# A change to a kernel

A Trainium2 kernel in Tile for eight cores. Each change is traced through the code before it is run; then its result is given, and at the end why.

## The inputs

From the reference program:

~~~python
kernel_name = 'mk_adaln_d1_jaxref_r8_e23f24'
_drawn_inputs = setup_float32
def setup_float32(seed: int=0):
    np.random.seed(seed)
    _w = jnp.asarray
    def _L0_attn_setup():
        import jax, jax.numpy as jnp
        import numpy as np
        HIDDEN = 128
        B, S = (8, 256)
        key = jax.random.key(0)
        k_in, k_w, k_b = jax.random.split(key, 3)
        inputs = jax.random.normal(k_in, (B, S, HIDDEN), dtype=jnp.float32)
        Wq = jax.random.normal(k_w, (HIDDEN, HIDDEN), dtype=jnp.float32) / np.sqrt(HIDDEN)
        bq = jax.random.normal(k_b, (HIDDEN,), dtype=jnp.float32) * 0.01
        return {'inputs': inputs, 'Wq': Wq, 'bq': bq}
    _L0_attn_in = _L0_attn_setup()
    def _L0_ffn_setup():
        import jax, jax.numpy as jnp
        import numpy as np
        B, S, H, FFN, E = (2, 256, 128, 512, 8)
        key = jax.random.key(0)
        k0, k1, k2, k3 = jax.random.split(key, 4)
        return {'hidden_states': jax.random.normal(k0, (B, S, H), dtype=jnp.float32), 'Wr': jax.random.normal(k1, (H, E), dtype=jnp.float32) * 0.02, 'br': jnp.zeros((E,), dtype=jnp.float32), 'W1': jax.random.normal(k2, (E, H, FFN), dtype=jnp.float32) * 0.02, 'W2': jax.random.normal(k3, (E, FFN, H), dtype=jnp.float32) * 0.02}
    _L0_ffn_in = _L0_ffn_setup()
    _L0_c = _w((lambda *s: np.random.randn(*s).astype(np.float32) * 0.05)(16, 128))
    _L0_wmod = _w((lambda *s: np.random.randn(*s).astype(np.float32) * 0.05)(128, 6 * 128) * 128 ** (-0.5))
    _d = {'L0_attn_inputs': _L0_attn_in['inputs'], 'L0_attn_Wq': _L0_attn_in['Wq'], 'L0_attn_bq': _L0_attn_in['bq'], 'L0_ffn_Wr': _L0_ffn_in['Wr'], 'L0_ffn_br': _L0_ffn_in['br'], 'L0_ffn_W1': _L0_ffn_in['W1'], 'L0_ffn_W2': _L0_ffn_in['W2'], 'L0_c': _L0_c, 'L0_wmod': _L0_wmod}
    _x0 = _d['L0_attn_inputs']
    _d['L0_attn_inputs'] = jax.random.normal(jax.random.fold_in(jax.random.key(0), 1), (16, 512, 128), dtype=_x0.dtype)
    del _x0
    return _d
def setup_float32(seed=0):
    import zlib
    import numpy as np
    out = dict(_drawn_inputs(seed))
    spreads = {'L0_ffn_br': (0.0, 0.8)}
    factors = {'L0_attn_bq': 8.0, 'L0_ffn_Wr': 8.0, 'L0_ffn_W1': 7.475, 'L0_ffn_W2': 7.415}
    for name, (base, spread) in spreads.items():
        noise = np.random.default_rng([zlib.crc32(name.encode()), seed]).standard_normal(out[name].shape)
        drawn = base * np.exp(spread * noise) if base else spread * noise
        out[name] = jnp.asarray(drawn.astype(out[name].dtype))
    for name, factor in factors.items():
        out[name] = (out[name] * factor).astype(out[name].dtype)
    return out
def setup_inputs():
    return {k: jnp.asarray(v).astype(jnp.bfloat16) for k, v in setup_float32(0).items()}
~~~

## The kernel

This version passes the check below.

~~~python
from concourse import mybir, bass
from concourse.bass import RemoteDMATransfer, Dst
from concourse.libnrt import get_dma_mask_from_physical, logical_to_physical_core_id, PhysicalAddress
from concourse.masks import make_identity
BF=mybir.dt.bfloat16; F32=mybir.dt.float32; F16=mybir.dt.float16; I32=mybir.dt.int32
A=mybir.ActivationFunctionType; ALU=mybir.AluOpType; AX=mybir.AxisListType
ET=mybir.EngineType
NW = 15
NS = NW * 64
def input_shard_spec():
    return {"L0_attn_inputs": (("core_a", "core_b", "hbm"), None, None), "L0_c": (("core_a", "core_b", "hbm"), None)}
def kernel(tc, ins, outs):
    nc = tc.nc
    V, S, T, G = nc.vector, nc.scalar, nc.tensor, nc.gpsimd
    x, c, wmod = ins["L0_attn_inputs"], ins["L0_c"], ins["L0_wmod"]
    Wq, bq, Wr, br = ins["L0_attn_Wq"], ins["L0_attn_bq"], ins["L0_ffn_Wr"], ins["L0_ffn_br"]
    W1, W2 = ins["L0_ffn_W1"], ins["L0_ffn_W2"]
    with tc.sbuf_pool(name="const", bufs=1) as cp, tc.sbuf_pool(name="work", bufs=2) as wp, \
            tc.psum_pool(name="pbig", bufs=3) as pb, tc.psum_pool(name="psm", bufs=2) as ps:
        xa = cp.tile([128, 2, 4, 128], BF, name="xa")
        nc.sync.dma_start(out=xa[:], in_=x[:, :, :].flatten().rearrange("(b p j h) -> p b j h", b=2, p=128, h=128))
        rows = cp.tile([3, 128], BF, name="rows")
        nc.scalar.dma_start(out=rows[0:2, :], in_=c[:, :])
        nc.scalar.dma_start(out=rows[2:3, :], in_=bq[:].rearrange("(a h) -> a h", a=1))
        wm = cp.tile([128, 768], BF, name="wm")
        nc.scalar.dma_start(out=wm[:], in_=wmod[:, :])
        wq = cp.tile([128, 128], BF, name="wq")
        nc.sync.dma_start(out=wq[:], in_=Wq[:, :])
        wr = cp.tile([128, 8], BF, name="wr")
        nc.sync.dma_start(out=wr[:], in_=Wr[:, :])
        brt = cp.tile([1, 8], BF, name="brt")
        nc.sync.dma_start(out=brt[:], in_=br[:].rearrange("(a h) -> a h", a=1))
        w1 = cp.tile([128, 8, 512], BF, name="w1")
        nc.sync.dma_start(out=w1[:], in_=W1[:, :, :].rearrange("e h f -> h e f"))
        w2 = cp.tile([128, 8, 512], BF, name="w2")
        nc.sync.dma_start(out=w2[:], in_=W2[:, :, :].rearrange("e (p c) h -> p e (c h)", p=128))
        idf = cp.tile([128, 128], F32, name="idf")
        make_identity(nc, idf[:])
        idb = cp.tile([128, 128], BF, name="idb")
        V.tensor_copy(idb[:], idf[:])
        id16 = cp.tile([128, 128], F16, name="id16")
        V.tensor_copy(id16[:], idf[:])
        onesf = cp.tile([128, 128], F32, name="onesf")
        V.memset(onesf[:], 1.0)
        onesb = cp.tile([128, 128], BF, name="onesb")
        V.memset(onesb[:], 1.0)
        ub = cp.tile([128, 128], BF, name="ub")
        G.affine_select(out=ub[:], in_=onesb[:], pattern=[[1, 128]], compare_op=ALU.is_gt, fill=0.0, base=0, channel_multiplier=-1)
        iof = cp.tile([128, NS], F16, name="iof")
        G.iota(iof[:], pattern=[[1, NS]], base=0, channel_multiplier=0, allow_small_or_imprecise_dtypes=True)
        slc = cp.tile([128, 8], F32, name="slc")
        G.iota(slc[:], pattern=[[128, 8]], base=0, channel_multiplier=1, allow_small_or_imprecise_dtypes=True)
        eo = cp.tile([128, 8], F32, name="eo")
        G.iota(eo[:], pattern=[[64, 8]], base=0, channel_multiplier=0, allow_small_or_imprecise_dtypes=True)
        eo2 = cp.tile([128, 8], F32, name="eo2")
        G.iota(eo2[:], pattern=[[-64, 8]], base=448, channel_multiplier=0, allow_small_or_imprecise_dtypes=True)
        mi = cp.tile([1, 7, 8], F32, name="mi")
        G.iota(mi[:], pattern=[[1, 7], [0, 8]], base=0, channel_multiplier=0, allow_small_or_imprecise_dtypes=True)
        rst = cp.tile([128, 4, 8], F32, name="rst")
        V.memset(rst[:], 1.0)
        V.memset(rst[:, :, 0:1], 0.0)
        ptr = ps.tile([128, 512], BF, name="sm")
        T.transpose(ptr[:, 0:3], rows[:], idb[0:3, 0:3])
        T.transpose(ptr[:, 128:256], wq[:], idb[:])
        cT = cp.tile([128, 4], F32, name="cT")
        V.tensor_copy(cT[:, 0:3], ptr[:, 0:3])
        wqT = cp.tile([128, 128], F32, name="wqT")
        S.copy(wqT[:], ptr[:, 128:256])
        bqc = cT[:, 2:3]
        th = cp.tile([128, 2], F32, name="th")
        S.activation(th[:], cT[:, 0:2], A.Tanh, scale=0.5)
        V.tensor_scalar(out=th[:], in0=th[:], scalar1=0.5, scalar2=0.5, op0=ALU.mult, op1=ALU.add)
        V.tensor_tensor(out=th[:], in0=th[:], in1=cT[:, 0:2], op=ALU.mult)
        sil = cp.tile([128, 4], BF, name="sil")
        V.tensor_copy(sil[:, 0:2], th[:])
        V.tensor_tensor(out=sil[:, 2:4], in0=th[:], in1=sil[:, 0:2], op=ALU.subtract)
        pm = ps.tile([128, 512], F32, name="sm")
        for i in (0, 1, 2, 5, 4, 3):
            T.matmul(pm[:, i * 4:i * 4 + 4], wm[:, i * 128:(i + 1) * 128], sil[:], start=True, stop=True)
        mod = cp.tile([128, 6, 2], F32, name="mod")
        modl = cp.tile([128, 6, 4], F32, name="modl")
        V.tensor_copy(modl[:].rearrange("p a b -> p (a b)"), pm[:, 0:24])
        V.tensor_tensor(out=mod[:], in0=modl[:, :, 0:2], in1=modl[:, :, 2:4], op=ALU.add)
        V.tensor_scalar(out=mod[:, 1:5:3, :], in0=mod[:, 1:5:3, :], scalar1=1.0, scalar2=None, op0=ALU.add)
        sg = cp.tile([128, 2, 2], F32, name="sg")
        gg = cp.tile([128, 2, 2], F32, name="gg")
        gs = mod[:, 2:6:3, :]
        V.tensor_scalar(out=sg[:], in0=gs, scalar1=0.0, scalar2=2.0, op0=ALU.is_ge, op1=ALU.mult)
        V.tensor_scalar(out=gg[:], in0=gs, scalar1=-1.0, scalar2=0.25, op0=ALU.mult, op1=ALU.max)
        V.tensor_tensor(out=gg[:], in0=gs, in1=gg[:], op=ALU.max)
        V.scalar_tensor_tensor(out=gs, in0=sg[:], scalar=-1.0, in1=gg[:], op0=ALU.add, op1=ALU.mult)
        M = lambda i, b: mod[:, i, b:b + 1]
        MB = lambda i, n: mod[:, i, :].rearrange("p (b o) -> p b o", o=1).to_broadcast([128, 2, n])
        def rsqrt(v, y, n):
            t = wp.tile([128, 8], I32, name="rt")
            V.tensor_single_scalar(out=t[:, 0:n], in_=v.bitcast(I32), scalar=1, op=ALU.logical_shift_right)
            V.tensor_scalar(out=y.bitcast(I32), in0=t[:, 0:n], scalar1=-1, scalar2=0x5f3759df, op0=ALU.mult, op1=ALU.add)
            q = wp.tile([128, 8], F32, name="rq")
            for _ in range(2):
                V.tensor_tensor(out=q[:, 0:n], in0=y, in1=y, op=ALU.mult)
                V.scalar_tensor_tensor(out=q[:, 0:n], in0=q[:, 0:n], scalar=-0.5, in1=v, op0=ALU.mult, op1=ALU.mult)
                V.scalar_tensor_tensor(out=y, in0=q[:, 0:n], scalar=1.5, in1=y, op0=ALU.add, op1=ALU.mult)
        st = cp.tile([128, 8, 6], F32, name="st")
        mv = cp.tile([128, 8, 2], F32, name="mv")
        for k in range(8):
            V.bn_stats(out=st[:, k, :], in_=xa[:, k // 4, k % 4, :])
            V.bn_aggr(out=mv[:, k, :], in_=st[:, k, :])
        v1 = cp.tile([128, 8], F32, name="v1")
        rs1 = cp.tile([128, 8], F32, name="rs1")
        V.tensor_scalar(out=v1[:], in0=mv[:, :, 1], scalar1=1e-5, scalar2=None, op0=ALU.add)
        rsqrt(v1[:], rs1[:], 8)
        n1 = cp.tile([128, 8, 128], BF, name="n1")
        for k in range(8):
            V.tensor_scalar(out=n1[:, k, :], in0=xa[:, k // 4, k % 4, :], scalar1=mv[:, k, 0:1], scalar2=rs1[:, k:k + 1], op0=ALU.subtract, op1=ALU.mult)
        dga = cp.tile([128, 2, 128], BF, name="dga")
        for b in range(2):
            V.tensor_scalar(out=dga[:, b, :], in0=idb[:], scalar1=M(2, b), scalar2=None, op0=ALU.mult)
        R = cp.tile([128, 2, 18], F32, name="R")
        sums = cp.tile([128, 2, 35], F32, name="sums")
        gaw = cp.tile([128, 2, 9], F32, name="gaw")
        V.memset(R[:, :, 8:9], 1.0)
        V.tensor_tensor(out=R[:, :, 0:8], in0=wr[:].rearrange("p (o e) -> p o e", o=1).to_broadcast([128, 2, 8]), in1=MB(4, 8), op=ALU.mult)
        V.tensor_tensor(out=gaw[:], in0=R[:, :, 0:9], in1=MB(2, 9), op=ALU.mult)
        pg = ps.tile([128, 512], F32, name="sm")
        T.matmul(pg[:, 0:18], wqT[:], gaw[:].rearrange("p b e -> p (b e)"), start=True, stop=True)
        gpre = pg[:, 0:18].rearrange("p (b e) -> p b e", b=2)
        V.tensor_tensor(out=R[:, :, 9:18], in0=gpre, in1=MB(1, 9), op=ALU.mult)
        V.tensor_copy(sums[:, :, 0:18], R[:])
        V.tensor_tensor(out=sums[:, :, 18:27], in0=gpre, in1=MB(0, 9), op=ALU.mult)
        V.scalar_tensor_tensor(out=sums[:, :, 18:27], in0=gaw[:], scalar=bqc, in1=sums[:, :, 18:27], op0=ALU.mult, op1=ALU.add)
        V.tensor_tensor(out=sums[:, :, 27:35], in0=wr[:].rearrange("p (o e) -> p o e", o=1).to_broadcast([128, 2, 8]), in1=MB(3, 8), op=ALU.mult)
        V.tensor_tensor(out=sums[0:1, :, 27:35], in0=sums[0:1, :, 27:35], in1=brt[:].rearrange("p (o e) -> p o e", o=1).to_broadcast([1, 2, 8]), op=ALU.add)
        V.tensor_scalar(out=sums[:, :, 0:8], in0=sums[:, :, 0:8], scalar1=-1.0 / 128, scalar2=None, op0=ALU.mult)
        Rh = cp.tile([128, 2, 2, 18], BF, name="Rh")
        V.tensor_copy(Rh[:, 0], R[:])
        V.tensor_tensor(out=Rh[:, 1], in0=R[:], in1=Rh[:, 0], op=ALU.subtract)
        gbb = cp.tile([128, 2], BF, name="gbb")
        V.tensor_copy(gbb[:], mod[:, 5, :])
        T.matmul(pg[:, 64:134], onesf[:], sums[:].rearrange("p b e -> p (b e)"), start=True, stop=True)
        for b in range(2):
            T.matmul(pg[:, 256 + b * 128:384 + b * 128], gbb[:, b:b + 1].to_broadcast([128, 128]), idb[:], start=True, stop=True)
        rb = cp.tile([128, 2, 35], F32, name="rb")
        V.tensor_copy(rb[:].rearrange("p b e -> p (b e)"), pg[:, 64:134])
        gbr = cp.tile([128, 2, 128], F32, name="gbr")
        S.copy(gbr[:].rearrange("p a h -> p (a h)"), pg[:, 256:512])
        RB = lambda b, lo, hi: rb[:, b, lo:hi].rearrange("p (o e) -> p o e", o=1).to_broadcast([128, 4, hi - lo])
        CB = lambda ap, n: ap.rearrange("p (j o) -> p j o", o=1).to_broadcast([128, 4, n])
        mine = cp.tile([128, 2, 512], BF, name="mine")
        gath = cp.tile([128, 2, 8, 512], BF, name="gath")
        scale = 128 ** -0.5
        w1v = w1[:].rearrange("p e (f c) -> p e c f", c=4)
        w2v = w2[:].rearrange("p e (c h) -> p e c h", c=4)
        def batch(b):
            xT = wp.tile([128, 512], BF, name="xT")
            px = ps.tile([128, 512], BF, name="sm")
            for j in range(4):
                T.transpose(px[:, j * 128:(j + 1) * 128], xa[:, b, j, :], idb[:])
            S.copy(xT[:], px[:])
            pt = ps.tile([128, 512], BF, name="sm")
            for j in range(4):
                T.transpose(pt[:, j * 128:(j + 1) * 128], n1[:, b * 4 + j, :], idb[:])
            hT = wp.tile([128, 512], BF, name="hT")
            S.activation(hT[:], pt[:], A.Identity, scale=M(1, b), bias=M(0, b))
            pq = ps.tile([128, 512], F32, name="sm")
            T.matmul(pq[:], wq[:], hT[:], start=True, stop=True)
            QT = wp.tile([128, 512], BF, name="QT")
            S.activation(QT[:], pq[:], A.Identity, bias=bqc)
            sT = [pb.tile([128, 2, 512], F32, name="big") for _ in range(2)]
            mx = wp.tile([128, 4], BF, name="mx")
            for j in range(4):
                T.matmul(sT[j // 2][:, j % 2, :], QT[:, j * 128:(j + 1) * 128], QT[:], start=True, stop=True)
            vx = wp.tile([128, 4, 147], BF, name="vx")
            pv = ps.tile([128, 512], F32, name="sm")
            for j in range(4):
                T.matmul(pv[:, j * 128:(j + 1) * 128], QT[:, j * 128:(j + 1) * 128], dga[:, b, :], start=True, stop=True)
            S.copy(vx[:, :, 0:128], pv[:].rearrange("p (j h) -> p j h", j=4))
            G.memset(vx[:, :, 146:147], 1.0)
            for h in range(2):
                V.tensor_reduce(out=mx[:, h * 2:h * 2 + 2], in_=sT[h][:], op=ALU.max, axis=AX.X, negate=True)
            yield
            pr = ps.tile([128, 512], F32, name="sm")
            prv = pr[:, 0:72].rearrange("p (j e) -> p j e", j=4)
            for j in range(4):
                for k in range(2):
                    T.matmul(prv[:, j, :], xT[:, j * 128:(j + 1) * 128], Rh[:, k, b, :], start=(k == 0), stop=(k == 1))
            Lk = wp.tile([128, 4, 9], F32, name="Lk")
            V.tensor_tensor(out=Lk[:], in0=prv[:, :, 0:9], in1=RB(b, 18, 27), op=ALU.add)
            vw = wp.tile([128, 4, 9], F32, name="vw")
            V.tensor_tensor(out=vw[:], in0=RB(b, 9, 18), in1=CB(mv[:, b * 4:b * 4 + 4, 0], 9), op=ALU.mult)
            V.tensor_tensor(out=vw[:], in0=prv[:, :, 9:18], in1=vw[:], op=ALU.subtract)
            V.tensor_tensor(out=vw[:], in0=vw[:], in1=CB(rs1[:, b * 4:b * 4 + 4], 9), op=ALU.mult)
            V.tensor_copy(vx[:, :, 128:137], vw[:])
            V.tensor_tensor(out=vx[:, :, 137:146], in0=vw[:], in1=vx[:, :, 128:137], op=ALU.subtract)
            for j in range(4):
                for q in range(4):
                    T.matmul(sT[j // 2][:, j % 2, q * 128:(q + 1) * 128], mx[:, q:q + 1].to_broadcast([128, 128]), idb[:], start=False, stop=True, skip_group_check=True)
            PT = wp.tile([128, 4, 512], BF, name="PT")
            for h in range(2):
                S.activation(PT[:, 2 * h:2 * h + 2, :], sT[h][:], A.Exp, scale=scale)
            po = pb.tile([128, 2, 512], F32, name="big")
            pov = po[:].rearrange("p a (c n) -> p (a c) n", c=2)
            for j in range(4):
                for k in range(4):
                    T.matmul(pov[:, j, 0:147], PT[:, k, j * 128:(j + 1) * 128], vx[:, k, :], start=(k == 0), stop=(k == 3))
            yield
            dn = wp.tile([128, 4], F32, name="dn")
            V.reciprocal(out=dn[:], in_=pov[:, :, 146])
            x2 = wp.tile([128, 4, 128], BF, name="x2")
            st2 = wp.tile([128, 4, 6], F32, name="st2")
            mv2 = wp.tile([128, 4, 2], F32, name="mv2")
            for j in range(4):
                V.scalar_tensor_tensor(out=x2[:, j, :], in0=pov[:, j, 0:128], scalar=dn[:, j:j + 1], in1=xa[:, b, j, :], op0=ALU.mult, op1=ALU.add)
                V.bn_stats(out=st2[:, j, :], in_=x2[:, j, :])
                V.bn_aggr(out=mv2[:, j, :], in_=st2[:, j, :])
            lg = wp.tile([128, 4, 9], F32, name="lg")
            ah = wp.tile([128, 4, 9], F32, name="ah")
            V.tensor_copy(ah[:], pov[:, :, 128:137])
            V.tensor_tensor(out=lg[:], in0=ah[:], in1=pov[:, :, 137:146], op=ALU.add)
            V.tensor_tensor(out=lg[:], in0=lg[:], in1=CB(dn[:], 9), op=ALU.mult)
            V.tensor_tensor(out=lg[:], in0=lg[:], in1=Lk[:], op=ALU.add)
            u9 = wp.tile([128, 4, 8], F32, name="u9")
            V.tensor_tensor(out=u9[:], in0=RB(b, 0, 8), in1=lg[:, :, 8:9].to_broadcast([128, 4, 8]), op=ALU.mult)
            l8 = wp.tile([128, 4, 8], F32, name="l8")
            V.tensor_tensor(out=l8[:], in0=lg[:, :, 0:8], in1=u9[:], op=ALU.add)
            v2 = wp.tile([128, 4], F32, name="v2")
            rs2 = wp.tile([128, 4], F32, name="rs2")
            V.tensor_scalar(out=v2[:], in0=mv2[:, :, 1], scalar1=1e-5, scalar2=None, op0=ALU.add)
            rsqrt(v2[:], rs2[:], 4)
            V.tensor_tensor(out=l8[:], in0=l8[:], in1=CB(rs2[:], 8), op=ALU.mult)
            V.tensor_tensor(out=l8[:], in0=l8[:], in1=RB(b, 27, 35), op=ALU.add)
            lm = wp.tile([128, 4], F32, name="lm")
            V.tensor_reduce(out=lm[:], in_=l8[:], op=ALU.max, axis=AX.X)
            eq = wp.tile([128, 4, 8], F32, name="eq")
            inc = wp.tile([128, 4, 8], F32, name="inc")
            mk = wp.tile([128, 4, 8], BF, name="mk")
            fl = lambda t: t[:].rearrange("p j e -> p (j e)")
            V.tensor_tensor(out=eq[:], in0=l8[:], in1=CB(lm[:], 8), op=ALU.is_equal)
            V.tensor_tensor_scan(out=fl(inc), data0=fl(rst), data1=fl(eq), initial=0.0, op0=ALU.mult, op1=ALU.add)
            V.scalar_tensor_tensor(out=mk[:], in0=inc[:], scalar=1.0, in1=eq[:], op0=ALU.is_equal, op1=ALU.mult)
            mp = wp.tile([128, 4], F32, name="mp")
            S.activation(mp[:], lm[:], A.Tanh, scale=0.5)
            yield
            pk = ps.tile([128, 512], F32, name="sm")
            pkv = pk[:, 0:32].rearrange("p (j e) -> p j e", j=4)
            for j in range(4):
                T.matmul(pk[:, 32:40], onesb[:], mk[:, j, :], start=(j == 0), stop=(j == 3))
            T.matmul(pk[:, 0:32], ub[:], fl(mk), start=True, stop=False)
            for j in range(3):
                n = 3 - j
                T.matmul(pkv[:, j + 1:4, :], onesb[:], mk[:, j:j + 1, :].to_broadcast([128, n, 8]), start=False, stop=(j == 2))
            ni = wp.tile([128, 8], I32, name="ni")
            V.tensor_scalar(out=ni[:], in0=pk[:, 32:40], scalar1=63.0, scalar2=None, op0=ALU.add)
            V.tensor_single_scalar(out=ni[:], in_=ni[:], scalar=6, op=ALU.logical_shift_right)
            nov = wp.tile([128, 8], F32, name="nov")
            V.tensor_scalar(out=nov[:], in0=ni[:], scalar1=-1.0, scalar2=0.0, op0=ALU.add, op1=ALU.max)
            oi = wp.tile([128, 8], F32, name="oi")
            V.tensor_tensor_scan(out=oi[:], data0=onesf[:, 0:8], data1=nov[:], initial=0.0, op0=ALU.mult, op1=ALU.add)
            ec = wp.tile([1, 7, 8], F32, name="ec")
            V.tensor_tensor(out=ec[:], in0=oi[0:1, :].rearrange("p (o e) -> p o e", o=1).to_broadcast([1, 7, 8]), in1=mi[:], op=ALU.is_le)
            es = wp.tile([1, 7], F32, name="es")
            V.tensor_reduce(out=es[:], in_=ec[:], op=ALU.add, axis=AX.X)
            ei = wp.tile([1, 7], I32, name="ei")
            V.tensor_scalar(out=ei[:], in0=es[:], scalar1=7.0, scalar2=None, op0=ALU.min)
            _, ev = nc.values_load_multi_w_load_instructions(ei[0:1, 0:7], engines=[ET.SP], min_val=0, max_val=7, skip_runtime_bounds_check_because="clamped on device")
            s1 = wp.tile([128, 7, 512], BF, name="s1")
            s2 = wp.tile([128, 7, 512], BF, name="s2")
            for m in range(7):
                nc.sync.dma_start(out=s1[:, m, :], in_=W1[bass.ds(ev[m], 1), :, :].rearrange("e h f -> h (e f)"))
                nc.sync.dma_start(out=s2[:, m, :], in_=W2[bass.ds(ev[m], 1), :, :].rearrange("e (p c) h -> p (e c h)", p=128))
            cE = wp.tile([128, 8], F32, name="cE")
            V.tensor_tensor(out=cE[:], in0=oi[:], in1=nov[:], op=ALU.subtract)
            V.scalar_tensor_tensor(out=cE[:], in0=cE[:], scalar=64.0, in1=eo2[:], op0=ALU.mult, op1=ALU.add)
            B8 = lambda t: t[:].rearrange("p (o e) -> p o e", o=1).to_broadcast([128, 4, 8])
            dd = wp.tile([128, 4, 8], F32, name="dd")
            V.scalar_tensor_tensor(out=dd[:], in0=pkv, scalar=64.0, in1=B8(cE), op0=ALU.is_ge, op1=ALU.mult)
            V.tensor_tensor(out=dd[:], in0=dd[:], in1=pkv, op=ALU.add)
            V.tensor_tensor(out=dd[:], in0=dd[:], in1=B8(eo), op=ALU.add)
            V.tensor_tensor(out=dd[:], in0=dd[:], in1=mk[:], op=ALU.mult)
            de = wp.tile([128, 4], F32, name="de")
            V.tensor_reduce(out=de[:], in_=dd[:], op=ALU.add, axis=AX.X)
            d16 = wp.tile([128, 4], F16, name="d16")
            V.tensor_copy(d16[:], de[:])
            n2 = wp.tile([128, 4, 128], BF, name="n2")
            pe = wp.tile([128, 4, NS], BF, name="pe")
            for j in range(4):
                V.tensor_scalar(out=n2[:, j, :], in0=x2[:, j, :], scalar1=mv2[:, j, 0:1], scalar2=rs2[:, j:j + 1], op0=ALU.subtract, op1=ALU.mult)
                V.tensor_scalar(out=pe[:, j, :], in0=iof[:], scalar1=de[:, j:j + 1], scalar2=None, op0=ALU.is_equal)
            V.tensor_scalar(out=mp[:], in0=mp[:], scalar1=0.5, scalar2=0.5, op0=ALU.mult, op1=ALU.add)
            pd = ps.tile([128, 512], F32, name="sm")
            for j in range(4):
                T.matmul(pd[:, j * 128:(j + 1) * 128], d16[:, j:j + 1].to_broadcast([128, 128]), id16[:], start=True, stop=True)
            dr = wp.tile([128, 512], F16, name="dr")
            S.copy(dr[:], pd[:])
            pX = pb.tile([128, 2, 512], F32, name="big")
            for h, w in ((0, 512), (1, NS - 512)):
                for j in range(4):
                    T.matmul(pX[:, h, 0:w], n2[:, j, :], pe[:, j, h * 512:h * 512 + w], start=(j == 0), stop=(j == 3))
            xs = wp.tile([128, NS], BF, name="xs")
            S.activation(xs[:, 0:NS], pX[:].rearrange("p a n -> p (a n)")[:, 0:NS], A.Identity, scale=M(4, b), bias=M(3, b))
            q = wp.tile([128, 8, 512], BF, name="q")
            for w in range(8):
                V.tensor_scalar(out=q[:, w, :], in0=dr[:], scalar1=slc[:, w:w + 1], scalar2=None, op0=ALU.is_equal)
            yield
            s1v = s1[:].rearrange("p e (f c) -> p e c f", c=4)
            s2v = s2[:].rearrange("p e (c h) -> p e c h", c=4)
            py = pb.tile([128, 2, 512], F32, name="big")
            for g in range(4):
                p1 = pb.tile([128, 4, 4, 64], F32, name="big")
                nwin = min(4, NW - g * 4)
                for i in range(nwin):
                    w = g * 4 + i
                    for k in range(4):
                        lw = w1v[:, w, k, :] if w < 8 else s1v[:, w - 8, k, :]
                        T.matmul(p1[:, i, k, :], lw, xs[:, w * 64:w * 64 + 64], start=True, stop=True)
                gl = wp.tile([128, 4, 4, 64], BF, name="gl")
                S.activation(gl[:, 0:nwin], p1[:, 0:nwin], A.Gelu)
                for i2 in range(2):
                    blk = g * 2 + i2
                    for k in range(4):
                        for i3 in range(2):
                            i = min(i2 * 2 + i3, nwin - 1)
                            w = g * 4 + i
                            rw = w2v[:, w, k, :] if w < 8 else s2v[:, w - 8, k, :]
                            T.matmul(py[i3 * 64:i3 * 64 + 64, blk // 4, (blk % 4) * 128:(blk % 4) * 128 + 128], gl[:, i, k, :], rw, start=(k == 0), stop=(k == 3))
            Y = wp.tile([128, 8, 128], BF, name="Y")
            for h in range(2):
                V.tensor_tensor(out=Y[:, h * 4:h * 4 + 4, :], in0=py[:, h, :].rearrange("p (j h) -> p j h", j=4), in1=gbr[:, b:b + 1, :].to_broadcast([128, 4, 128]), op=ALU.mult)
            yield
            pf = ps.tile([128, 512], F32, name="sm")
            for j in range(4):
                for w in range(8):
                    T.matmul(pf[:, j * 128:(j + 1) * 128], q[:, w, j * 128:(j + 1) * 128], Y[:, w, :], start=(w == 0), stop=(w == 7))
            for j in range(4):
                V.scalar_tensor_tensor(out=mine[:, b, j * 128:(j + 1) * 128], in0=pf[:, j * 128:(j + 1) * 128], scalar=mp[:, j:j + 1], in1=x2[:, j, :], op0=ALU.mult, op1=ALU.add)
        B = [batch(0), batch(1)]
        for b in (0, 1, 0, 1, 0, 1, 0, 1, 0, 1, 0, 1):
            next(B[b], None)
        ov = outs[0][:].flatten().rearrange("(r b p f) -> p r b f", r=8, b=2, p=128)
        with tc.collective(replica_groups=[list(range(8))], shared_outs=[gath[:]], sems=2) as cc:
            for b in range(2):
                for arm in tc.SwitchCoreId([ET.Pool, ET.SP], n=512):
                    rank = arm.logical % 8
                    base = arm.logical - rank
                    def ph(r): return logical_to_physical_core_id((base + r) % 128, arm.node_id_4, trn_type="TRN2")
                    p0 = ph(0)
                    dpa = PhysicalAddress.from_phys(p0)
                    mask = get_dma_mask_from_physical(arm.pa.phys, p0)
                    cc.remote_dma_fused([RemoteDMATransfer(dma_engine_mask=mask, src=mine[:, b, :], dsts=[Dst(gath[:, b, rank, :], rid=dpa.rid, pnc=dpa.pnc, write_sem=cc.sems[b].sem)])])
                    if rank == 0:
                        tot = sum(bin(get_dma_mask_from_physical(ph(r), p0)).count("1") for r in range(8))
                        cc.wait_inc(cc.sems[b], tot, acquire=[gath[:, b]])
                        nc.sync.dma_start(out=ov[:, :, b, :], in_=gath[:, b])
~~~

## The check

Each version is built for the chip and then run in the instruction-level simulator with its race detector on. The run must end, and the outputs must be finite and agree with the reference within bounds. A version can fail by a data race, a semaphore race, a deadlock, NaN or inf, wrong values, a read of memory that it has not written, or a refusal by the build. The simulator fills memory that was never written with NaN and refuses most reads of bytes that still belong to an earlier tile. Tile gives a tile its slot at its first write; tiles of one tag take their slots in the order in which the code first writes them, while other ready work may be reordered; a deadlock over slots is found when the kernel is built. The race detector takes semaphore waits and drains, with what follows from them, as order. Queue order serves between TensorE's matmuls and transposes, except in the row-tile case below; on another engine it does not order a compute instruction's write after an earlier compute instruction's read, whatever the distance. It also counts as data races, when nothing orders them, two engines on one PSUM bank and 32-partition quadrant, reads included; two matmuls from different row tiles of one tiling mode into one bank and quadrant; and two Pool instructions in which different Q7 cores both read or both write the same 16 partitions, the cores being counted from each operand's start partition. A wait on an engine's compute instruction covers its earlier compute instructions. Most reads of SBUF or PSUM bytes last written under another tensor's name are refused, padding included.

## Change 1, to the kernel above

~~~diff
--- before.py
+++ after.py
@@ -1,7 +1,6 @@
 from concourse import mybir, bass
 from concourse.bass import RemoteDMATransfer, Dst
 from concourse.libnrt import get_dma_mask_from_physical, logical_to_physical_core_id, PhysicalAddress
-from concourse.masks import make_identity
 BF=mybir.dt.bfloat16; F32=mybir.dt.float32; F16=mybir.dt.float16; I32=mybir.dt.int32
 A=mybir.ActivationFunctionType; ALU=mybir.AluOpType; AX=mybir.AxisListType
 ET=mybir.EngineType
@@ -34,18 +33,22 @@
         nc.sync.dma_start(out=w1[:], in_=W1[:, :, :].rearrange("e h f -> h e f"))
         w2 = cp.tile([128, 8, 512], BF, name="w2")
         nc.sync.dma_start(out=w2[:], in_=W2[:, :, :].rearrange("e (p c) h -> p e (c h)", p=128))
-        idf = cp.tile([128, 128], F32, name="idf")
-        make_identity(nc, idf[:])
-        idb = cp.tile([128, 128], BF, name="idb")
-        V.tensor_copy(idb[:], idf[:])
-        id16 = cp.tile([128, 128], F16, name="id16")
-        V.tensor_copy(id16[:], idf[:])
+        onesb = cp.tile([128, 128], BF, name="onesb")
+        V.memset(onesb[:], 1.0)
         onesf = cp.tile([128, 128], F32, name="onesf")
         V.memset(onesf[:], 1.0)
-        onesb = cp.tile([128, 128], BF, name="onesb")
-        V.memset(onesb[:], 1.0)
+        warm = pb.tile([128, 2, 512], F32, name="big")
+        for _ in range(24):
+            T.matmul(warm[:, 0, 0:128], onesb[:], onesb[:], start=True, stop=True)
+        idb = cp.tile([128, 128], BF, name="idb")
+        G.affine_select(out=idb[:], in_=onesb[:], pattern=[[1, 128]], compare_op=ALU.is_equal, fill=0.0, base=0, channel_multiplier=-1)
+        id16 = cp.tile([128, 128], F16, name="id16")
+        G.tensor_copy(id16[:], idb[:])
         ub = cp.tile([128, 128], BF, name="ub")
         G.affine_select(out=ub[:], in_=onesb[:], pattern=[[1, 128]], compare_op=ALU.is_gt, fill=0.0, base=0, channel_multiplier=-1)
+        addc = cp.tile([128, 6, 2], F32, name="addc")
+        V.memset(addc[:], 0.0)
+        V.memset(addc[:, 1:5:3, :], 1.0)
         iof = cp.tile([128, NS], F16, name="iof")
         G.iota(iof[:], pattern=[[1, NS]], base=0, channel_multiplier=0, allow_small_or_imprecise_dtypes=True)
         slc = cp.tile([128, 8], F32, name="slc")
@@ -69,25 +72,23 @@
         bqc = cT[:, 2:3]
         th = cp.tile([128, 2], F32, name="th")
         S.activation(th[:], cT[:, 0:2], A.Tanh, scale=0.5)
-        V.tensor_scalar(out=th[:], in0=th[:], scalar1=0.5, scalar2=0.5, op0=ALU.mult, op1=ALU.add)
-        V.tensor_tensor(out=th[:], in0=th[:], in1=cT[:, 0:2], op=ALU.mult)
         sil = cp.tile([128, 4], BF, name="sil")
-        V.tensor_copy(sil[:, 0:2], th[:])
-        V.tensor_tensor(out=sil[:, 2:4], in0=th[:], in1=sil[:, 0:2], op=ALU.subtract)
+        sf = cp.tile([128, 2], F32, name="sf")
+        V.scalar_tensor_tensor(out=sil[:, 0:2], in0=th[:], scalar=1.0, in1=cT[:, 0:2], op0=ALU.add, op1=ALU.mult)
+        V.scalar_tensor_tensor(out=sf[:], in0=th[:], scalar=1.0, in1=cT[:, 0:2], op0=ALU.add, op1=ALU.mult)
+        V.tensor_tensor(out=sil[:, 2:4], in0=sf[:], in1=sil[:, 0:2], op=ALU.subtract)
         pm = ps.tile([128, 512], F32, name="sm")
         for i in (0, 1, 2, 5, 4, 3):
-            T.matmul(pm[:, i * 4:i * 4 + 4], wm[:, i * 128:(i + 1) * 128], sil[:], start=True, stop=True)
+            for k in range(2):
+                T.matmul(pm[:, i * 2:i * 2 + 2], wm[:, i * 128:(i + 1) * 128], sil[:, k * 2:k * 2 + 2], start=(k == 0), stop=(k == 1))
         mod = cp.tile([128, 6, 2], F32, name="mod")
-        modl = cp.tile([128, 6, 4], F32, name="modl")
-        V.tensor_copy(modl[:].rearrange("p a b -> p (a b)"), pm[:, 0:24])
-        V.tensor_tensor(out=mod[:], in0=modl[:, :, 0:2], in1=modl[:, :, 2:4], op=ALU.add)
-        V.tensor_scalar(out=mod[:, 1:5:3, :], in0=mod[:, 1:5:3, :], scalar1=1.0, scalar2=None, op0=ALU.add)
+        V.scalar_tensor_tensor(out=mod[:], in0=pm[:, 0:12].rearrange("p (a b) -> p a b", b=2), scalar=0.5, in1=addc[:], op0=ALU.mult, op1=ALU.add)
         sg = cp.tile([128, 2, 2], F32, name="sg")
         gg = cp.tile([128, 2, 2], F32, name="gg")
         gs = mod[:, 2:6:3, :]
         V.tensor_scalar(out=sg[:], in0=gs, scalar1=0.0, scalar2=2.0, op0=ALU.is_ge, op1=ALU.mult)
-        V.tensor_scalar(out=gg[:], in0=gs, scalar1=-1.0, scalar2=0.25, op0=ALU.mult, op1=ALU.max)
-        V.tensor_tensor(out=gg[:], in0=gs, in1=gg[:], op=ALU.max)
+        V.scalar_tensor_tensor(out=gg[:], in0=gs, scalar=-1.0, in1=gs, op0=ALU.mult, op1=ALU.max)
+        V.tensor_scalar(out=gg[:], in0=gg[:], scalar1=0.25, scalar2=None, op0=ALU.max)
         V.scalar_tensor_tensor(out=gs, in0=sg[:], scalar=-1.0, in1=gg[:], op0=ALU.add, op1=ALU.mult)
         M = lambda i, b: mod[:, i, b:b + 1]
         MB = lambda i, n: mod[:, i, :].rearrange("p (b o) -> p b o", o=1).to_broadcast([128, 2, n])
@@ -100,49 +101,65 @@
                 V.tensor_tensor(out=q[:, 0:n], in0=y, in1=y, op=ALU.mult)
                 V.scalar_tensor_tensor(out=q[:, 0:n], in0=q[:, 0:n], scalar=-0.5, in1=v, op0=ALU.mult, op1=ALU.mult)
                 V.scalar_tensor_tensor(out=y, in0=q[:, 0:n], scalar=1.5, in1=y, op0=ALU.add, op1=ALU.mult)
-        st = cp.tile([128, 8, 6], F32, name="st")
-        mv = cp.tile([128, 8, 2], F32, name="mv")
-        for k in range(8):
-            V.bn_stats(out=st[:, k, :], in_=xa[:, k // 4, k % 4, :])
-            V.bn_aggr(out=mv[:, k, :], in_=st[:, k, :])
+        nm1 = cp.tile([128, 8], F32, name="nm1")
         v1 = cp.tile([128, 8], F32, name="v1")
         rs1 = cp.tile([128, 8], F32, name="rs1")
-        V.tensor_scalar(out=v1[:], in0=mv[:, :, 1], scalar1=1e-5, scalar2=None, op0=ALU.add)
-        rsqrt(v1[:], rs1[:], 8)
+        nr1 = cp.tile([128, 8], F32, name="nr1")
         n1 = cp.tile([128, 8, 128], BF, name="n1")
-        for k in range(8):
-            V.tensor_scalar(out=n1[:, k, :], in0=xa[:, k // 4, k % 4, :], scalar1=mv[:, k, 0:1], scalar2=rs1[:, k:k + 1], op0=ALU.subtract, op1=ALU.mult)
+        st = cp.tile([128, 4, 6], F32, name="st")
+        mv = cp.tile([128, 4, 2], F32, name="mv")
+        sq = cp.tile([128, 8], F32, name="sq")
+        junk = cp.tile([128, 128], BF, name="junk")
+        for k in range(4):
+            V.bn_stats(out=st[:, k, :], in_=xa[:, 0, k, :])
+        for k in range(4):
+            V.bn_aggr(out=mv[:, k, :], in_=st[:, k, :])
+        V.tensor_scalar(out=v1[:, 0:4], in0=mv[:, :, 1], scalar1=1e-5, scalar2=None, op0=ALU.add)
+        V.tensor_scalar(out=nm1[:, 0:4], in0=mv[:, :, 0], scalar1=-1.0, scalar2=None, op0=ALU.mult)
+        for k in range(4):
+            S.activation(junk[:], xa[:, 1, k, :], A.Identity, accum_out=sq[:, k:k + 1])
+        V.tensor_scalar(out=nm1[:, 4:8], in0=sq[:, 0:4], scalar1=-1.0 / 128, scalar2=None, op0=ALU.mult)
+        for k in range(4):
+            S.activation(junk[:], xa[:, 1, k, :], A.Square, bias=nm1[:, 4 + k:5 + k], accum_out=sq[:, 4 + k:5 + k])
+        V.tensor_scalar(out=v1[:, 4:8], in0=sq[:, 4:8], scalar1=1.0 / 128, scalar2=1e-5, op0=ALU.mult, op1=ALU.add)
+        for b in range(2):
+            sl = slice(b * 4, b * 4 + 4)
+            rsqrt(v1[:, sl], rs1[:, sl], 4)
+            V.tensor_tensor(out=nr1[:, sl], in0=nm1[:, sl], in1=rs1[:, sl], op=ALU.mult)
+            for k in range(b * 4, b * 4 + 4):
+                S.activation(n1[:, k, :], xa[:, b, k % 4, :], A.Identity, scale=rs1[:, k:k + 1], bias=nr1[:, k:k + 1])
         dga = cp.tile([128, 2, 128], BF, name="dga")
-        for b in range(2):
-            V.tensor_scalar(out=dga[:, b, :], in0=idb[:], scalar1=M(2, b), scalar2=None, op0=ALU.mult)
         R = cp.tile([128, 2, 18], F32, name="R")
         sums = cp.tile([128, 2, 35], F32, name="sums")
         gaw = cp.tile([128, 2, 9], F32, name="gaw")
-        V.memset(R[:, :, 8:9], 1.0)
-        V.tensor_tensor(out=R[:, :, 0:8], in0=wr[:].rearrange("p (o e) -> p o e", o=1).to_broadcast([128, 2, 8]), in1=MB(4, 8), op=ALU.mult)
-        V.tensor_tensor(out=gaw[:], in0=R[:, :, 0:9], in1=MB(2, 9), op=ALU.mult)
-        pg = ps.tile([128, 512], F32, name="sm")
-        T.matmul(pg[:, 0:18], wqT[:], gaw[:].rearrange("p b e -> p (b e)"), start=True, stop=True)
-        gpre = pg[:, 0:18].rearrange("p (b e) -> p b e", b=2)
-        V.tensor_tensor(out=R[:, :, 9:18], in0=gpre, in1=MB(1, 9), op=ALU.mult)
-        V.tensor_copy(sums[:, :, 0:18], R[:])
-        V.tensor_tensor(out=sums[:, :, 18:27], in0=gpre, in1=MB(0, 9), op=ALU.mult)
-        V.scalar_tensor_tensor(out=sums[:, :, 18:27], in0=gaw[:], scalar=bqc, in1=sums[:, :, 18:27], op0=ALU.mult, op1=ALU.add)
-        V.tensor_tensor(out=sums[:, :, 27:35], in0=wr[:].rearrange("p (o e) -> p o e", o=1).to_broadcast([128, 2, 8]), in1=MB(3, 8), op=ALU.mult)
-        V.tensor_tensor(out=sums[0:1, :, 27:35], in0=sums[0:1, :, 27:35], in1=brt[:].rearrange("p (o e) -> p o e", o=1).to_broadcast([1, 2, 8]), op=ALU.add)
-        V.tensor_scalar(out=sums[:, :, 0:8], in0=sums[:, :, 0:8], scalar1=-1.0 / 128, scalar2=None, op0=ALU.mult)
         Rh = cp.tile([128, 2, 2, 18], BF, name="Rh")
-        V.tensor_copy(Rh[:, 0], R[:])
-        V.tensor_tensor(out=Rh[:, 1], in0=R[:], in1=Rh[:, 0], op=ALU.subtract)
         gbb = cp.tile([128, 2], BF, name="gbb")
-        V.tensor_copy(gbb[:], mod[:, 5, :])
-        T.matmul(pg[:, 64:134], onesf[:], sums[:].rearrange("p b e -> p (b e)"), start=True, stop=True)
-        for b in range(2):
-            T.matmul(pg[:, 256 + b * 128:384 + b * 128], gbb[:, b:b + 1].to_broadcast([128, 128]), idb[:], start=True, stop=True)
         rb = cp.tile([128, 2, 35], F32, name="rb")
-        V.tensor_copy(rb[:].rearrange("p b e -> p (b e)"), pg[:, 64:134])
         gbr = cp.tile([128, 2, 128], F32, name="gbr")
-        S.copy(gbr[:].rearrange("p a h -> p (a h)"), pg[:, 256:512])
+        def router_consts():
+            for b in range(2):
+                V.tensor_scalar(out=dga[:, b, :], in0=idb[:], scalar1=M(2, b), scalar2=None, op0=ALU.mult)
+            V.memset(R[:, :, 8:9], 1.0)
+            V.tensor_tensor(out=R[:, :, 0:8], in0=wr[:].rearrange("p (o e) -> p o e", o=1).to_broadcast([128, 2, 8]), in1=MB(4, 8), op=ALU.mult)
+            V.tensor_tensor(out=gaw[:], in0=R[:, :, 0:9], in1=MB(2, 9), op=ALU.mult)
+            pg = ps.tile([128, 512], F32, name="sm")
+            T.matmul(pg[:, 0:18], wqT[:], gaw[:].rearrange("p b e -> p (b e)"), start=True, stop=True)
+            gpre = pg[:, 0:18].rearrange("p (b e) -> p b e", b=2)
+            V.tensor_tensor(out=R[:, :, 9:18], in0=gpre, in1=MB(1, 9), op=ALU.mult)
+            V.tensor_copy(sums[:, :, 0:18], R[:])
+            V.tensor_tensor(out=sums[:, :, 18:27], in0=gpre, in1=MB(0, 9), op=ALU.mult)
+            V.scalar_tensor_tensor(out=sums[:, :, 18:27], in0=gaw[:], scalar=bqc, in1=sums[:, :, 18:27], op0=ALU.mult, op1=ALU.add)
+            V.tensor_tensor(out=sums[:, :, 27:35], in0=wr[:].rearrange("p (o e) -> p o e", o=1).to_broadcast([128, 2, 8]), in1=MB(3, 8), op=ALU.mult)
+            V.tensor_tensor(out=sums[0:1, :, 27:35], in0=sums[0:1, :, 27:35], in1=brt[:].rearrange("p (o e) -> p o e", o=1).to_broadcast([1, 2, 8]), op=ALU.add)
+            V.tensor_scalar(out=sums[:, :, 0:8], in0=sums[:, :, 0:8], scalar1=-1.0 / 128, scalar2=None, op0=ALU.mult)
+            V.tensor_copy(Rh[:, 0], R[:])
+            V.tensor_tensor(out=Rh[:, 1], in0=R[:], in1=Rh[:, 0], op=ALU.subtract)
+            V.tensor_copy(gbb[:], mod[:, 5, :])
+            T.matmul(pg[:, 64:134], onesf[:], sums[:].rearrange("p b e -> p (b e)"), start=True, stop=True)
+            for b in range(2):
+                T.matmul(pg[:, 256 + b * 128:384 + b * 128], gbb[:, b:b + 1].to_broadcast([128, 128]), idb[:], start=True, stop=True)
+            V.tensor_copy(rb[:].rearrange("p b e -> p (b e)"), pg[:, 64:134])
+            S.copy(gbr[:].rearrange("p a h -> p (a h)"), pg[:, 256:512])
         RB = lambda b, lo, hi: rb[:, b, lo:hi].rearrange("p (o e) -> p o e", o=1).to_broadcast([128, 4, hi - lo])
         CB = lambda ap, n: ap.rearrange("p (j o) -> p j o", o=1).to_broadcast([128, 4, n])
         mine = cp.tile([128, 2, 512], BF, name="mine")
@@ -186,8 +203,8 @@
             Lk = wp.tile([128, 4, 9], F32, name="Lk")
             V.tensor_tensor(out=Lk[:], in0=prv[:, :, 0:9], in1=RB(b, 18, 27), op=ALU.add)
             vw = wp.tile([128, 4, 9], F32, name="vw")
-            V.tensor_tensor(out=vw[:], in0=RB(b, 9, 18), in1=CB(mv[:, b * 4:b * 4 + 4, 0], 9), op=ALU.mult)
-            V.tensor_tensor(out=vw[:], in0=prv[:, :, 9:18], in1=vw[:], op=ALU.subtract)
+            V.tensor_tensor(out=vw[:], in0=RB(b, 9, 18), in1=CB(nm1[:, b * 4:b * 4 + 4], 9), op=ALU.mult)
+            V.tensor_tensor(out=vw[:], in0=prv[:, :, 9:18], in1=vw[:], op=ALU.add)
             V.tensor_tensor(out=vw[:], in0=vw[:], in1=CB(rs1[:, b * 4:b * 4 + 4], 9), op=ALU.mult)
             V.tensor_copy(vx[:, :, 128:137], vw[:])
             V.tensor_tensor(out=vx[:, :, 137:146], in0=vw[:], in1=vx[:, :, 128:137], op=ALU.subtract)
@@ -206,26 +223,29 @@
             dn = wp.tile([128, 4], F32, name="dn")
             V.reciprocal(out=dn[:], in_=pov[:, :, 146])
             x2 = wp.tile([128, 4, 128], BF, name="x2")
-            st2 = wp.tile([128, 4, 6], F32, name="st2")
-            mv2 = wp.tile([128, 4, 2], F32, name="mv2")
-            for j in range(4):
-                V.scalar_tensor_tensor(out=x2[:, j, :], in0=pov[:, j, 0:128], scalar=dn[:, j:j + 1], in1=xa[:, b, j, :], op0=ALU.mult, op1=ALU.add)
-                V.bn_stats(out=st2[:, j, :], in_=x2[:, j, :])
-                V.bn_aggr(out=mv2[:, j, :], in_=st2[:, j, :])
             lg = wp.tile([128, 4, 9], F32, name="lg")
             ah = wp.tile([128, 4, 9], F32, name="ah")
             V.tensor_copy(ah[:], pov[:, :, 128:137])
             V.tensor_tensor(out=lg[:], in0=ah[:], in1=pov[:, :, 137:146], op=ALU.add)
             V.tensor_tensor(out=lg[:], in0=lg[:], in1=CB(dn[:], 9), op=ALU.mult)
             V.tensor_tensor(out=lg[:], in0=lg[:], in1=Lk[:], op=ALU.add)
+            for j in range(4):
+                V.scalar_tensor_tensor(out=x2[:, j, :], in0=pov[:, j, 0:128], scalar=dn[:, j:j + 1], in1=xa[:, b, j, :], op0=ALU.mult, op1=ALU.add)
+            nm2 = wp.tile([128, 4], F32, name="nm2")
+            v2 = wp.tile([128, 4], F32, name="v2")
+            rs2 = wp.tile([128, 4], F32, name="rs2")
+            nr2 = wp.tile([128, 4], F32, name="nr2")
+            sq2 = wp.tile([128, 4], F32, name="sq2")
+            V.tensor_scalar(out=nm2[:], in0=lg[:, :, 8], scalar1=-1.0 / 128, scalar2=None, op0=ALU.mult)
+            for j in range(4):
+                S.activation(junk[:], x2[:, j, :], A.Square, bias=nm2[:, j:j + 1], accum_out=sq2[:, j:j + 1])
+            V.tensor_scalar(out=v2[:], in0=sq2[:], scalar1=1.0 / 128, scalar2=1e-5, op0=ALU.mult, op1=ALU.add)
             u9 = wp.tile([128, 4, 8], F32, name="u9")
             V.tensor_tensor(out=u9[:], in0=RB(b, 0, 8), in1=lg[:, :, 8:9].to_broadcast([128, 4, 8]), op=ALU.mult)
             l8 = wp.tile([128, 4, 8], F32, name="l8")
             V.tensor_tensor(out=l8[:], in0=lg[:, :, 0:8], in1=u9[:], op=ALU.add)
-            v2 = wp.tile([128, 4], F32, name="v2")
-            rs2 = wp.tile([128, 4], F32, name="rs2")
-            V.tensor_scalar(out=v2[:], in0=mv2[:, :, 1], scalar1=1e-5, scalar2=None, op0=ALU.add)
             rsqrt(v2[:], rs2[:], 4)
+            V.tensor_tensor(out=nr2[:], in0=nm2[:], in1=rs2[:], op=ALU.mult)
             V.tensor_tensor(out=l8[:], in0=l8[:], in1=CB(rs2[:], 8), op=ALU.mult)
             V.tensor_tensor(out=l8[:], in0=l8[:], in1=RB(b, 27, 35), op=ALU.add)
             lm = wp.tile([128, 4], F32, name="lm")
@@ -283,7 +303,7 @@
             n2 = wp.tile([128, 4, 128], BF, name="n2")
             pe = wp.tile([128, 4, NS], BF, name="pe")
             for j in range(4):
-                V.tensor_scalar(out=n2[:, j, :], in0=x2[:, j, :], scalar1=mv2[:, j, 0:1], scalar2=rs2[:, j:j + 1], op0=ALU.subtract, op1=ALU.mult)
+                S.activation(n2[:, j, :], x2[:, j, :], A.Identity, scale=rs2[:, j:j + 1], bias=nr2[:, j:j + 1])
                 V.tensor_scalar(out=pe[:, j, :], in0=iof[:], scalar1=de[:, j:j + 1], scalar2=None, op0=ALU.is_equal)
             V.tensor_scalar(out=mp[:], in0=mp[:], scalar1=0.5, scalar2=0.5, op0=ALU.mult, op1=ALU.add)
             pd = ps.tile([128, 512], F32, name="sm")
@@ -297,10 +317,10 @@
                     T.matmul(pX[:, h, 0:w], n2[:, j, :], pe[:, j, h * 512:h * 512 + w], start=(j == 0), stop=(j == 3))
             xs = wp.tile([128, NS], BF, name="xs")
             S.activation(xs[:, 0:NS], pX[:].rearrange("p a n -> p (a n)")[:, 0:NS], A.Identity, scale=M(4, b), bias=M(3, b))
+            yield
             q = wp.tile([128, 8, 512], BF, name="q")
             for w in range(8):
                 V.tensor_scalar(out=q[:, w, :], in0=dr[:], scalar1=slc[:, w:w + 1], scalar2=None, op0=ALU.is_equal)
-            yield
             s1v = s1[:].rearrange("p e (f c) -> p e c f", c=4)
             s2v = s2[:].rearrange("p e (c h) -> p e c h", c=4)
             py = pb.tile([128, 2, 512], F32, name="big")
@@ -324,29 +344,35 @@
                             T.matmul(py[i3 * 64:i3 * 64 + 64, blk // 4, (blk % 4) * 128:(blk % 4) * 128 + 128], gl[:, i, k, :], rw, start=(k == 0), stop=(k == 3))
             Y = wp.tile([128, 8, 128], BF, name="Y")
             for h in range(2):
-                V.tensor_tensor(out=Y[:, h * 4:h * 4 + 4, :], in0=py[:, h, :].rearrange("p (j h) -> p j h", j=4), in1=gbr[:, b:b + 1, :].to_broadcast([128, 4, 128]), op=ALU.mult)
+                S.copy(Y[:, h * 4:h * 4 + 4, :].rearrange("p j h -> p (j h)"), py[:, h, :])
             yield
             pf = ps.tile([128, 512], F32, name="sm")
             for j in range(4):
                 for w in range(8):
                     T.matmul(pf[:, j * 128:(j + 1) * 128], q[:, w, j * 128:(j + 1) * 128], Y[:, w, :], start=(w == 0), stop=(w == 7))
-            for j in range(4):
-                V.scalar_tensor_tensor(out=mine[:, b, j * 128:(j + 1) * 128], in0=pf[:, j * 128:(j + 1) * 128], scalar=mp[:, j:j + 1], in1=x2[:, j, :], op0=ALU.mult, op1=ALU.add)
-        B = [batch(0), batch(1)]
-        for b in (0, 1, 0, 1, 0, 1, 0, 1, 0, 1, 0, 1):
-            next(B[b], None)
+            fo = wp.tile([128, 4, 128], BF, name="fo")
+            for j in range(4):
+                V.scalar_tensor_tensor(out=fo[:, j, :], in0=pf[:, j * 128:(j + 1) * 128], scalar=mp[:, j:j + 1], in1=gbr[:, b, :], op0=ALU.mult, op1=ALU.mult)
+            V.tensor_tensor(out=mine[:, b, :], in0=fo[:].rearrange("p j h -> p (j h)"), in1=x2[:].rearrange("p j h -> p (j h)"), op=ALU.add)
+            send(cc, b)
         ov = outs[0][:].flatten().rearrange("(r b p f) -> p r b f", r=8, b=2, p=128)
+        def send(cc, b):
+            for arm in tc.SwitchCoreId([ET.Pool, ET.SP], n=512):
+                rank = arm.logical % 8
+                base = arm.logical - rank
+                def ph(r): return logical_to_physical_core_id((base + r) % 128, arm.node_id_4, trn_type="TRN2")
+                p0 = ph(0)
+                dpa = PhysicalAddress.from_phys(p0)
+                mask = get_dma_mask_from_physical(arm.pa.phys, p0)
+                cc.remote_dma_fused([RemoteDMATransfer(dma_engine_mask=mask, src=mine[:, b, :], dsts=[Dst(gath[:, b, rank, :], rid=dpa.rid, pnc=dpa.pnc, write_sem=cc.sems[b].sem)])])
+                if rank == 0:
+                    tot = sum(bin(get_dma_mask_from_physical(ph(r), p0)).count("1") for r in range(8))
+                    cc.wait_inc(cc.sems[b], tot, acquire=[gath[:, b]])
+                    nc.sync.dma_start(out=ov[:, :, b, :], in_=gath[:, b])
         with tc.collective(replica_groups=[list(range(8))], shared_outs=[gath[:]], sems=2) as cc:
-            for b in range(2):
-                for arm in tc.SwitchCoreId([ET.Pool, ET.SP], n=512):
-                    rank = arm.logical % 8
-                    base = arm.logical - rank
-                    def ph(r): return logical_to_physical_core_id((base + r) % 128, arm.node_id_4, trn_type="TRN2")
-                    p0 = ph(0)
-                    dpa = PhysicalAddress.from_phys(p0)
-                    mask = get_dma_mask_from_physical(arm.pa.phys, p0)
-                    cc.remote_dma_fused([RemoteDMATransfer(dma_engine_mask=mask, src=mine[:, b, :], dsts=[Dst(gath[:, b, rank, :], rid=dpa.rid, pnc=dpa.pnc, write_sem=cc.sems[b].sem)])])
-                    if rank == 0:
-                        tot = sum(bin(get_dma_mask_from_physical(ph(r), p0)).count("1") for r in range(8))
-                        cc.wait_inc(cc.sems[b], tot, acquire=[gath[:, b]])
-                        nc.sync.dma_start(out=ov[:, :, b, :], in_=gath[:, b])
+            B = [batch(0), batch(1)]
+            for b in (0, "c", 1, 0, 0, 1, 0, 1, 0, 1, 0, 1, 1):
+                if b == "c":
+                    router_consts()
+                else:
+                    next(B[b], None)
~~~

### Trace

1. Hunks in the diff's order.
 - Import: `make_identity` goes.
 - Constants: `idf` goes; `idb` and `id16` come from Pool; `warm` (tag "big") takes 24 matmuls; `addc` is new.
 - Modulation: `th` is folded into `sil`; `sf` is new; `pm` shrinks to 12 columns accumulated over k; `mod` comes from one op; `gg` is reordered.
 - Statistics: `st` and `mv` shrink to 4 blocks; `nm1`, `nr1`, `sq`, `junk` are new; `n1` moves to ScalarE.
 - Router constants: the writes of `dga`, `R`, `gaw`, `sums`, `Rh`, `gbb`, `rb`, `gbr` go into `router_consts()`.
 - `vw` uses `nm1`. Layer norm 2 uses `nm2`, `sq2`, `nr2`. `n2` is on ScalarE. One yield moves before `q`.
 - `Y` is a plain copy; `gbr` is applied in `fo`; `send(cc, b)` is called in the batch.
 - Driver: `(0, "c", 1, 0, 0, 1, 0, 1, 0, 1, 0, 1, 1)` inside the collective.

2. Constants. `idf` was read only by `make_identity` and the two copies, all removed. `onesb` is now memset before `warm` and before both `affine_select` calls. `idb` keeps `onesb` where f - p equals 0 and fills 0 elsewhere, which is an identity. `id16` copies `idb` on Pool from SBUF to SBUF, with the same partitions on both sides, and both tiles are tracked. `addc` is zeroed, then planes 1 and 4 become 1, the same planes that formerly received 1.0. `warm` writes 128 fp32 columns of one bank and is never read; its slot can return after the 24 matmuls.

3. Modulation. Is the factor two lost? `sil[:, 0:2]` holds (tanh + 1)·c, twice the SiLU; `sf` is its fp32 form and `sil[:, 2:4]` the rounding remainder. For i = 0 the k = 0 matmul starts columns 0:2 and k = 1 adds to them. For i = 5, columns 10:12 behave alike. A later `start=True` clears the bank's written bits, as the Trainium skill's PSUM page states, but the earlier pair is already finished and its data stay. `mod` then takes 0.5·pm + `addc`, with one PSUM input. Values agree. `gg` is max(max(-g, g), 0.25), as before.

4. Statistics. Batch 0 uses bn_stats on `xa[:, 0, k, :]`, k = 0..3. Batch 1 sums by Identity into `sq[:, 0:4]`, sets `nm1[:, 4:8]` to minus the mean, then sums squares of x + nm1 into `sq[:, 4:8]`; dividing by 128 and adding 1e-5 gives the variance term. `rsqrt` runs on columns 0:4, then 4:8, with n = 4. `n1` = x·rs1 + nm1·rs1 is correct. `accum_out` is fp32, so no narrow accumulation is met. All eight columns of `nm1` and `rs1` are written before `n1`.

5. Router constants. Which names do the batches read, and when is `router_consts()` called? The driver begins `0`, then `"c"`, then `1`. So the first `next(B[0])` traces batch 0 up to its first yield before any line of `router_consts` is traced. Reads in that segment:
 - `xa`, `idb`, `n1`: written.
 - `M(1, b)`, `M(0, b)`: `mod`, written.
 - `wq`, `bqc`: written.
 - `T.matmul(pv[:, j * 128:(j + 1) * 128], QT[:, j * 128:(j + 1) * 128], dga[:, b, :], start=True, stop=True)`: `dga`.

6. Who writes `dga`? After the change the top level has only `dga = cp.tile([128, 2, 128], BF, name="dga")`. The only write, `V.tensor_scalar(out=dga[:, b, :], in0=idb[:], scalar1=M(2, b), ...)`, is now the first loop in `router_consts`. The previous top-level loop is a removed line. Could the `pv` matmuls have moved behind the first yield? No hunk touches the batch between its start and the `Lk` lines; the matmuls stand before `S.copy(vx[:, :, 0:128], ...)` and the `mx` reductions, all before the first yield.

7. By hand: trip 1, b = 0: j = 0 reads `dga[:, 0, :]`, 256 bytes per partition, with no writer traced; j = 1, 2, 3 do the same. Trip 2, "c": both halves are written. Trip 3, b = 1: `dga[:, 1, :]` is read after the write. Dependencies follow traced order, so for batch 0 the later write is a write after a read and cannot feed those four matmuls. Could reordering rescue it? Scheduling keeps tracked dependencies, so the read stays first. `dga` is the only tile with this name in a bufs=1 pool, so no earlier write supplies the bytes.

8. What does it meet first? The bytes are unwritten, or there is no placement yet, since a slot comes with the first write. On printed facts, it is a read of memory never written; carried further, NaN would go through `pv` into `vx`, `po` and `x2`. A builder complaint about a tile read with no slot is conceivable, but no printed line shows one.

9. Other router names. `Rh`, `rb` and `gbr` are read only in segments 2, 3 and 6. Batch 0's second segment is the fourth driver entry, after "c". `pg` in `router_consts` takes an "sm" slot between batch 0's `pv` and batch 1's `px`, and its readers are within the same function. No fault there.

10. Layer norm 2. Column 8 of `R` is 1, so `lg[:, :, 8]` is the row sum of x2 and `nm2` its negated mean up to rounding. `sq2` is written for j = 0..3 before `v2`. `n2` = x2·rs2 + nr2 is correct.

11. Driver counts. Five yields need six `next` calls; the list has six zeros and six ones. `send`, `ov` and `cc` are bound before any generator reaches `send`. `fo` = pf·mp·gbr, and adding x2 equals the earlier result, since the gate column commutes with the sum over q. `q` moves one segment later but still precedes `pf`. `Y` is written by ScalarE into SBUF, which is legal.

12. Weighing: the only certain fault is batch 0's four `pv` matmuls reading `dga[:, 0, :]` before `router_consts()` writes it. It lies in the traced order and is met on every schedule and on all eight cores. The forecast is a read of unwritten memory; a build-time refusal or hang over the unplaced tile is the lesser alternative.

Verdict before the run: it reads memory that it has not written, or goes out of bounds (chance of passing: 3 in 100).

### Result

The version read memory that it had not written, or went out of bounds.

~~~text
concourse.bass_interp.WorkerFailure: Worker process crashed during simulation: 1 (exit code 1), 2 (exit code 1), 3 (exit code 1), 4 (exit code 1), 5 (exit code 1), 6 (exit code 1), 7 (exit code 1), 8 (exit code 1)
Worker 1 raised RuntimeError: Attempt to read data for sbuf tensor dga_268 (id: 47) accessed memory that's uninitialized
(The other workers' errors are in this exception's `raised`, and on stderr.)
~~~

## Trying a fix

Steps 5 to 7 found this fault: `sbuf tensor dga_268` is the `dga` that batch 0's `pv` matmuls read before `router_consts()` writes it. The write needs only `idb` and `mod`, so it can return beside the allocation, leaving the new driver order intact.

~~~diff
--- before.py
+++ after.py
@@ -130,4 +130,6 @@
                 S.activation(n1[:, k, :], xa[:, b, k % 4, :], A.Identity, scale=rs1[:, k:k + 1], bias=nr1[:, k:k + 1])
         dga = cp.tile([128, 2, 128], BF, name="dga")
+        for b in range(2):
+            V.tensor_scalar(out=dga[:, b, :], in0=idb[:], scalar1=M(2, b), scalar2=None, op0=ALU.mult)
         R = cp.tile([128, 2, 18], F32, name="R")
         sums = cp.tile([128, 2, 35], F32, name="sums")
@@ -138,6 +140,4 @@
         gbr = cp.tile([128, 2, 128], F32, name="gbr")
         def router_consts():
-            for b in range(2):
-                V.tensor_scalar(out=dga[:, b, :], in0=idb[:], scalar1=M(2, b), scalar2=None, op0=ALU.mult)
             V.memset(R[:, :, 8:9], 1.0)
             V.tensor_tensor(out=R[:, :, 0:8], in0=wr[:].rearrange("p (o e) -> p o e", o=1).to_broadcast([128, 2, 8]), in1=MB(4, 8), op=ALU.mult)
~~~

Both halves of `dga` are now written before the driver starts, after `idb` and the final `mod`, so the `pv` matmuls read written bytes. No tile, slot or count is added. `Rh`, `rb` and `gbr` are first read after "c". What remains is a fault hidden so far: the ScalarE accumulations into `sq` and `sq2`, or `send` in the middle of the collective while batch 1 still computes. Neither shows a fault on the printed lines, so a pass is likely. Chance of passing: 84 in 100.

The patched version passed the check.

The run confirms that the patched version passes the check; it was not run on a chip. The patch cures the fault: `dga` now holds its data when batch 0's `pv` matmuls read it. It gives up a small part of the change, the deferral of two VectorE writes past batch 0's first segment. By the code, listing `"c"` before the first `0` would also mend it (not run), but would defer none of the router constants.

## Why change 1 failed

The bytes that a plain matmul (not a transpose) reads must have been written: the check fails its read of memory that the version has not written. Under Tile the write must also be traced before the read, because a write traced later is ordered after the read. Before the change the top-level loop over b wrote both halves of `dga` before any batch began. A chip would be harmed too (not run): whatever SBUF held there would pass through `pv` into `vx`, `po` and `x2` of batch 0.

The trace in hindsight. The forecast before the first run was right. Steps 5 to 7 decided it: the driver order, the single remaining writer, and the read in batch 0's first segment. One sentence is false but harmless: step 4 closes by saying that all eight columns of `rs1` are written before `n1`. In the loop over b, `n1` blocks 0 to 3 are written before `rsqrt` fills `rs1[:, 4:8]`; each block reads only its own column, which is written by then. The result settles step 8's doubt: the build accepted the tile and the simulator refused the read. The patched version, which differs from the failing one only in the place of the moved loop, also bears out, under this check, that the parts covered by steps 2 to 4 and 9 to 11 meet no fault.

To carry over. When setup code is moved into a function or generator that a driver calls later, list every tile it writes and check, in the driver's order, that no earlier segment reads bytes that are meant to come from one of the moved writes.
